# A change to a kernel

A Trainium2 kernel in raw Bass. Each change is traced through the code before it is run; then its result is given, and at the end why.

## The inputs

The reference program's inputs, by name, type and shape:

~~~text
x: float32 [1250, 512]
src: int32 [20000]
dst: int32 [20000]
L0_gnn_adj_norm_sp: float32 [1]
L0_gnn_W: float32 [512, 512]
L0_gnn_b: float32 [512]
L0_gnn_gamma: float32 [512]
L0_gnn_beta: float32 [512]
L0_ffn_router_w: float32 [512, 16]
L0_ffn_router_b: float32 [16]
L0_ffn_w1: float32 [16, 512, 256]
L0_ffn_b1: float32 [16, 256]
L0_ffn_w2: float32 [16, 256, 512]
L0_ffn_b2: float32 [16, 512]
L1_gnn_W_qkv: float32 [1536, 512]
L1_gnn_b_qkv: float32 [1536]
L1_gnn_W_ff: float32 [512, 512]
L1_gnn_b_ff: float32 [512]
L1_ffn_ln_scale: float32 [512]
L1_ffn_ln_bias: float32 [512]
L1_ffn_shared_in_w: float32 [2048, 512]
L1_ffn_shared_out_w: float32 [512, 1024]
L1_ffn_shared_out_b: float32 [512]
L1_ffn_expert_in_w: float32 [2048, 512]
L1_ffn_expert_out_weight: float32 [8, 512, 1024]
L1_ffn_expert_out_bias: float32 [8, 512]
L1_ffn_group_gate_w: float32 [2, 512]
L1_ffn_expert_gate_w: float32 [8, 512]
L1_ffn_group_bias: float32 [2]
L1_ffn_expert_bias: float32 [8]
~~~

## The kernel

This version passes the check below. Parts that the changes do not touch are left out, as marked.

~~~python
import numpy as np
import concourse.bass as bass
from concourse import mybir
from contextlib import ExitStack
F32 = mybir.dt.float32
F32R = mybir.dt.float32r
BF16 = mybir.dt.bfloat16
F16 = mybir.dt.float16
U16 = mybir.dt.uint16
I32 = mybir.dt.int32
ALU = mybir.AluOpType
ACT = mybir.ActivationFunctionType
AX = mybir.AxisListType
N = 1250
D = 512
# ... lines 16 to 20 left out
SPANS = [(0, 500), (500, 500), (1000, 250)]
# ... lines 22 to 25 left out
R1, H1 = 16, 256
TOP1 = 4
HEADS, DK = 8, 64
# ... lines 29 to 35 left out
def shared_memory(nc, *tiles):
    with ExitStack() as here:
        return [here.enter_context(nc.sbuf_tensor(n, s, t)) for n, s, t in tiles]
# ... lines 39 to 44 left out
def adjacency_stage(nc, k, d):
    ctx = ExitStack()
    sb = lambda n, s, t: ctx.enter_context(nc.sbuf_tensor(n, s, t))
    pb = lambda n, s, t: ctx.enter_context(nc.psum_tensor(n, s, t))
    sem = lambda n: nc.alloc_semaphore(name=n)
# ... lines 50 to 65 left out
        before = sb("before", [NT, NT], F32)
# ... lines 67 to 361 left out
class NextNorm:
# ... lines 363 to 377 left out
    def scalar(self, nc, k, act, between=None):
        for t in range(NT + 2):
            if between and t:
                between(t - 1)
            if t < NT:
                act.wait_ge(self.moments, t + 1)
                nc.scalar.activation(k.STD[:, t:t + 1], k.MV[:, t, 1:2], ACT.Sqrt, bias=k.EPSC[0:TP, 0:1]).then_inc(self.std, 1)
            if t >= 2:
                act.wait_ge(self.turned, t - 1)
                nc.scalar.activation(k.XT[:, :, (t - 2) * TP:(t - 1) * TP],
                                     self.banks[(t - 2) % len(self.banks)][:, 0:DC * TP].rearrange("p (c n) -> p c n", n=TP),
                                     ACT.Copy).then_inc(self.taken, 1)
# ... lines 390 to 403 left out
def graph_stage(nc, k, d):
    ctx = ExitStack()
    pb = lambda n, s, t: ctx.enter_context(nc.psum_tensor(n, s, t))
    sem = lambda n: nc.alloc_semaphore(name=n)
    with ctx:
        bank = [pb(f"gbank{i}", [128, 512], F32) for i in range(6)]
# ... lines 410 to 423 left out
        squared, std_done, gain, scaled, back_mm, added = sem("squared"), sem("std_done"), sem("gain"), sem("scaled"), sem("back_mm"), sem("added")
        nextnorm = NextNorm(sem, "m", bank[0:4])
        rows_stored, blank, blanked = sem("rows_stored"), sem("blank"), sem("blanked")
        BLANK = ctx.enter_context(nc.sbuf_tensor("BLANK", [128, D], F32))
        with nc.Block() as block:
            @block.sync
            def _(sp):
# ... lines 431 to 433 left out
                for part in (k.f_rows_in[:, 0:D], k.f_rows_in[:, D:H2], k.f_rows_out):
                    sp.dma_start(part.rearrange("(h p) c -> p h c", p=128),
                                 BLANK[:, :].unsqueeze(1).to_broadcast([128, part.shape[0] // 128, D])).then_inc(blanked, 16)
                for t in range(NT):
                    sp.wait_ge(nextnorm.rows, t + 1)
# ... lines 439 to 442 left out
            def _(dve):
                for t in range(NT + 1):
# ... lines 445 to 450 left out
                    if t:
                        dve.wait_ge(logged, t)
                        dve.wait_ge(unlinked, t)
                        nc.vector.tensor_tensor(k.NM[:, t - 1, :], k.NM[:, t - 1, :], LOGC[(t - 1) % 2][:, :],
                                                ALU.subtract).then_inc(mask_done, 1)
# ... lines 456 to 459 left out
                nc.vector.tensor_scalar(TOTAL[:, :], TOTAL[:, :], 1.0 / N, None, ALU.mult).then_inc(total_step, 1)
# ... lines 461 to 463 left out
                nc.vector.tensor_tensor(SHIFT[:, :], k.COLS[:, 0, :], SHIFT[:, :], ALU.subtract).then_inc(total_step, 1)
# ... lines 465 to 481 left out
            def _(act):
# ... lines 483 to 494 left out
                for n in range(3 * DC):
                    f, (c0, w) = n // 3, SPANS[n % 3]
                    act.wait_ge(z_mm, n + 1)
                    nc.scalar.activation(k.ZT[:, f, c0:c0 + w], bank[n % 6][:, 0:w], ACT.Identity, bias=SHIFT[:, f:f + 1]).then_inc(z_taken, 1)
# ... lines 499 to 504 left out
                nc.scalar.activation(VAR[:, :], VAR[:, :], ACT.Sqrt, bias=k.EPSC[:, 0:1], scale=1.0 / N).then_inc(std_done, 1)
                act.wait_ge(gain, 2)
                act.wait_ge(z_taken, 3 * DC)
                def scale(i, f):
                    c0, w = SPANS[i]
                    nc.scalar.activation(k.ZT[:, f, c0:c0 + w], k.ZT[:, f, c0:c0 + w], ACT.Identity, bias=k.COLS[:, 2, f:f + 1],
                                         scale=GAIN[:, f:f + 1]).then_inc(scaled, 1)
# ... lines 512 to 522 left out
            def _(pe):
# ... lines 524 to 551 left out
                def turn_back(t):
                    for i in range(t * TP // 500, (t * TP + TP - 1) // 500 + 1):
                        pe.wait_ge(scaled, DC * (i + 1))
# ... lines 555 to 559 left out
                def route(t):
                    pe.wait_ge(nextnorm.taken, t + 1)
# ... lines 562 to 582 left out
class Sorted:
    def __init__(self, nc, k, ctx, name, experts, top):
        sb = lambda n, s, t: ctx.enter_context(nc.sbuf_tensor(name + n, s, t))
        sem = lambda n: nc.alloc_semaphore(name=name + n)
# ... lines 587 to 631 left out
    def vector(self, nc, dve, places, totals):
# ... lines 633 to 643 left out
        chain(nc.vector.tensor_scalar(self.TAB[:, 0, :], self.TAB[:, 0, :], WHOLE, None, ALU.subtract))
# ... lines 645 to 649 left out
        for i, shift in enumerate((1, 2, 4, 8)):
# ... lines 651 to 676 left out
    def halves(self, engine, e):
        return engine.value_load(self.TABI[0:1, 0, bass.ds(e, 1)], min_val=1, max_val=(N + HALF_ROWS - 1) // HALF_ROWS)
    def base(self, engine, e):
        return engine.value_load(self.TABI[0:1, 1, bass.ds(e, 1)], min_val=0, max_val=halves_max(self.R, self.K) - 1)
    def total(self, engine):
        least = (N * self.K + HALF_ROWS - 1) // HALF_ROWS
        return engine.value_load(self.TABI[0:1, 2, self.R - 1:self.R], min_val=least, max_val=halves_max(self.R, self.K))
def mixture_stage(nc, k, d):
    ctx = ExitStack()
    sb = lambda n, s, t: ctx.enter_context(nc.sbuf_tensor(n, s, t))
    pb = lambda n, s, t: ctx.enter_context(nc.psum_tensor(n, s, t))
    sem = lambda n: nc.alloc_semaphore(name=n)
    HC = H1 // 128
    BACK = 6
# ... lines 691 to 696 stand in the diff
    rows_out = k.rows_out
    with ctx:
        W1 = [sb(f"W1_{p}", [128, DC, H1], F32) for p in range(2)]
        W2 = [sb(f"W2_{p}", [128, HC, D], F32) for p in range(2)]
        B1 = sb("B1", [128, HC, R1], F32)
        BIAS = sb("BIAS", [128, HC, HM], F32)
# ... lines 703 to 727 left out
        GT = sb("GT", [R1, N], F32)
        COL = sb("COL", [TP, 3, NT], F32)
        D1 = Sorted(nc, k, ctx, "m_", R1, TOP1)
        bank = [k.score[:, 512 * i:512 * (i + 1)] for i in range(3)] + [k.turn[:, 512 * i:512 * (i + 1)] for i in range(3)] + [k.message[:, :], k.ff[:, :]]
        ybank, tbank, hbank = bank[0:4], bank[4:6], bank[6:8]
        nextnorm = NextNorm(sem, "a", bank[3:5])
        w_ready = [sem(f"w_ready{p}") for p in range(2)]
# ... lines 735 to 746 left out
        def last_turn(engine, ahead=0):
            least, most = ((n - RING) // RING * RING - ahead for n in ((N * TOP1 + HALF_ROWS - 1) // HALF_ROWS, halves_max(R1, TOP1)))
            return engine.value_load(TURN_I[0:1, bass.ds(ahead // 2, 1)], min_val=least, max_val=most)
        with nc.Block() as block:
            @block.sync
            def _(sp):
                def load_weights(e, p):
                    sp.dma_start(W1[p][:, :, :], w1v[bass.ds(e, 1)].rearrange("o p c h -> p (o c) h")).then_inc(w_ready[p], 16)
                    sp.dma_start(W2[p][:, :, :], w2v[bass.ds(e, 1)].rearrange("o p c f -> p (o c) f")).then_inc(w_ready[p], 16)
# ... lines 756 to 766 left out
                sp.sem_inc(out_stored, 32)
# ... lines 768 to 779 left out
            def _(pool):
# ... lines 781 to 784 left out
                pool.wait_ge(k.bias_in, 48)
                pool.tensor_scalar(k.BQK[0:DK, :], k.BQK[0:DK, :], -SCALE, None, ALU.mult).then_inc(k.scaled, 1)
                pool.wait_ge(k.wqk_in[0], 16)
                pool.tensor_scalar(k.WQK[0][:, :, 0:DK], k.WQK[0][:, :, 0:DK], -SCALE, None, ALU.mult).then_inc(k.scaled, 1)
# ... lines 789 to 794 left out
                for i in range(RING):
                    pool.indirect_dma_start(SLOTS[:, i, :], None, k.rows[:, :],
                                            bass.IndirectOffsetOnAxis(WHO[:, i:i + 1], 0)).then_inc(row_in[i], 16)
                    if i:
                        pool.wait_ge(row_in[i - 1], 16)
                        pool.sem_inc(gathered, 1)
# ... lines 801 to 806 left out
                with pool.Fori(RING, turn, RING) as n:
                    for i in range(RING):
                        pool.wait_ge(current, n + i + 1)
                        pool.sem_inc(passed, 1)
                        pool.tensor_copy(NOW[:, i:i + 1], WHO[:, bass.ds(n + i, 1)]).then_inc(chosen, 1)
                        pool.wait_ge(chosen, n + i - RING + 2)
                        pool.sem_inc(passed, 1)
# ... lines 814 to 816 left out
                        pool.sem_inc(gathered, 1)
                pool.wait_ge(row_in[RING - 1], 4 * turn)
                pool.sem_inc(gathered, 1)
                pool.wait_ge(tail_in, 16 * LAST)
                pool.sem_inc(gathered, LAST + 2)
                pool.wait_ge(bias_added, NT)
                for r in range(TOP1):
                    pool.wait_ge(out_stored, 16 * stored[r] + 32)
                    pool.sem_inc(passed, 1)
                    for t in range(NT):
                        n = NT * r + t
                        if n >= BACK:
# ... lines 829 to 834 stand in the diff
                dve.wait_ge(numbered, 3)
                nc.vector.tensor_copy(COUNT[:, :], COUNT_I[:, :]).then_inc(numbered, 1)
                nc.vector.tensor_copy(TOKEN[:, :], TOKEN_I[:, :]).then_inc(numbered, 1)
                for e in range(R1):
# ... lines 839 to 850 left out
                nc.vector.tensor_tensor(LG[:, :, :], LG[:, :, :], COL[:, 0, :].unsqueeze(2).to_broadcast([TP, NT, R1]),
                                        ALU.subtract).then_inc(shifted, 1)
# ... lines 853 to 868 left out
                nc.vector.tensor_scalar(PLACE[:, 0, :], PLACE[:, 0, :], WHOLE, None, ALU.subtract).then_inc(settled, 1)
# ... lines 870 to 884 left out
                nc.vector.tensor_scalar(TURN[:, :], TURN[:, :], WHOLE, float(RING), ALU.subtract, ALU.mult).then_inc(settled, 1)
# ... lines 886 to 895 left out
                nc.vector.tensor_tensor(OWNER, BEGUN[:, :, 0:R1], BEGUN[:, :, 1:R1 + 1], ALU.subtract).then_inc(settled, 1)
# ... lines 897 to 911 left out
                for r in range(TOP1):
                    for t in range(NT):
# ... lines 914 to 916 left out
                            dve.wait_ge(back_added, n - NT + 1)
                        nc.vector.scalar_tensor_tensor(out=k.X[:, t, :], in0=RES[:, n % BACK, :], scalar=D1.WEIGHT[:, r, t:t + 1],
                                                       in1=k.X[:, t, :], op0=ALU.mult, op1=ALU.add).then_inc(back_added, 1)
                        if r == TOP1 - 1:
# ... lines 921 to 926 stand in the diff
                nc.scalar.activation(D1.GATE[:, :, :], LG[:, :, :], ACT.Exp).then_inc(exped, 1)
                for g, (t0, n) in enumerate(GROUPS):
                    act.wait_ge(gates_turned, g + 1)
                    nc.scalar.activation(GT[:, t0 * TP:(t0 + n) * TP], (hbank + ybank[3:4])[g][0:R1, 0:n * TP], ACT.Copy).then_inc(gates_copied, 1)
# ... lines 931 to 951 left out
                def half(g, rows, which):
                    for h in range(HC):
                        act.wait_ge(hid_mm, HC * g + h + 1)
                        nc.scalar.activation(HID[:, h, :], hbank[h][:, 0:HALF_ROWS], ACT.Relu,
                                             bias=BIAS[:, h, bass.ds(g, 1)]).then_inc(hid_done, 1)
# ... lines 957 to 961 left out
                act.sem_inc(y_copied, 1)
                act.sem_inc(current, RING)
                copy_current(0, SLOTS, slice(0, 1))
                copy_turned(0)
                copy_current(1, SLOTS, slice(1, 2))
                act.wait_ge(settled, OWNED_AT + 3 + 2 * HC)
                with act.Fori(0, ahead) as g:
# ... lines 969 to 975 stand in the diff
                pe.wait_ge(vstep, 11)
                for g, (t0, n) in enumerate(GROUPS):
                    for t in range(n):
                        last = nc.tensor.transpose((hbank + ybank[3:4])[g][0:R1, t * TP:(t + 1) * TP], D1.GATE[:, t0 + t, :], k.IDENT[0:TP, 0:TP])
                    last.then_inc(gates_turned, 1)
                pe.wait_ge(gates_copied, 3)
                def add_bias(t):
                    if 3 <= t < 7:
                        pe.wait_ge(bias_kept, t - 2)
                    bank = (hbank + ybank[0:1])[t % 3] if t < 7 else ybank[t - 6]
                    nc.tensor.matmul(bank[0:TP, :], GT[:, t * TP:(t + 1) * TP], k.B2[:, :], start=True, stop=True).then_inc(bias_mm, 1)
# ... lines 987 to 1004 left out
                with pe.Fori(0, R1 // 2) as u:
                    for p in range(2):
                        halves, base = D1.halves(pe, 2 * u + p), D1.base(pe, 2 * u + p)
                        with pe.Fori(base, base + halves) as g:
                            pe.wait_ge(w_ready[p], 32 * u + 32)
# ... lines 1010 to 1021 left out
                def project_first(t):
                    pe.wait_ge(nextnorm.taken, t + 1)
                    if t == 0:
                        pe.wait_ge(k.wv_in, 16)
                        pe.wait_ge(k.scaled, 2)
                    i = t // 4
                    for c in range(DC):
                        last = nc.tensor.matmul(bank[i][0:TP, 128 * (t % 4):128 * (t % 4 + 1)], k.XT[:, c, t * TP:(t + 1) * TP], k.WV[:, c, :],
                                                start=c == 0, stop=c == DC - 1)
                    if t in (3, 7, 9):
                        last.then_inc(k.v_mm, 1)
                        c0, w = SPANS[i]
                        for c in range(DC):
                            last = nc.tensor.matmul(bank[5 + i][:, 0:w], k.WQK[0][:, c, :], k.XT[:, c, c0:c0 + w], start=c == 0, stop=c == DC - 1)
                        last.then_inc(k.proj_mm, 1)
                nextnorm.tensor(nc, k, pe, project_first)
def load_projections(sp, k, d):
    sp.dma_start(k.BQK[:, :], d["qk_b"]).then_inc(k.bias_in, 16)
    sp.dma_start(k.BV[:, :], d["v_b"].rearrange("(a n) -> a n", a=1).to_broadcast([TP, D])).then_inc(k.bias_in, 16)
    sp.dma_start(k.BFF[:, :], d["ff_b"].rearrange("(a n) -> a n", a=1).to_broadcast([TP, D])).then_inc(k.bias_in, 16)
# ... lines 1042 to 1044 left out
def attention_stage(nc, k, d):
    ctx = ExitStack()
    sb = lambda n, s, t: ctx.enter_context(nc.sbuf_tensor(n, s, t))
    pb = lambda n, s, t: ctx.enter_context(nc.psum_tensor(n, s, t))
    sem = lambda n: nc.alloc_semaphore(name="t_" + n)
    UNITS = HEADS * NT
    UP, DOWN = slice(0, DK), slice(DK, 2 * DK)
# ... lines 1052 to 1055 left out
    LAST = HEADS * PLACE - 1 + OUT
    PREPARED = [LAST - 8, LAST - 7, LAST - 5, LAST - 3]
    def unit(s, stage):
        g, t = divmod(s - stage, PLACE)
# ... lines 1060 to 1068 stand in the diff
        PTL = [sb(f"PTL{p}", [TP, NT, 2 * TP], F32R) for p in range(2)]
        MTH = [sb(f"MTH{p}", [128, 2 * TP], F32R) for p in range(2)]
        MTL = [sb(f"MTL{p}", [128, 2 * TP], F32R) for p in range(2)]
        WFF = sb("WFF", [128, D], F32)
# ... lines 1073 to 1076 left out
        DEN = sb("DEN", [TP, UNITS], F32)
        score, turn, message, ff = k.score, k.turn, k.message, k.ff
        zeroed_scaled = sem("zeroed_scaled")
        bff_added = sem("bff_added")
# ... lines 1081 to 1087 stand in the diff
        den_step = sem("den_step")
        ff_mm, ff_scaled = sem("ff_mm"), sem("ff_scaled")
        out_added = [sem(f"out_added{p}") for p in range(2)]
        pt = lambda part, u, t0, n: part[u // 2 % 2][:, t0:t0 + n, TP * (u % 2):TP * (u % 2 + 1)]
        turn_tile = lambda t: turn[0:TP, 512 * (t // 4) + TP * (t % 4):512 * (t // 4) + TP * (t % 4 + 1)]
        def projected(g, i, half, w):
            bank = (turn[:, 1024:1536], message, ff)[i] if g == 0 else score[:, 512 * i:512 * (i + 1)]
            return bank[half, 0:w]
# ... lines 1096 to 1099 left out
        def pt_tiles(part, u, t0, n):
            nb = (n + 3) // 4
            return pt(part, u, t0, n).rearrange("p (b t) n -> p b t n", b=nb)
        with nc.Block() as block:
            @block.sync
            def _(sp):
                def load_ff(g):
                    for half in (UP, DOWN):
                        sp.dma_start(WFF[half, :], d["ff_w"][DK * g:DK * (g + 1), :]).then_inc(wff_in, 16)
                load_ff(0)
                for g in range(HEADS):
# ... lines 1111 to 1114 left out
                    if g + 2 < HEADS:
                        sp.wait_ge(proj_mm, 3 * g + 3)
# ... lines 1117 to 1120 left out
                sp.wait_ge(proj_mm, 3 * HEADS)
                for j, row in enumerate((d["ln_scale"], d["ln_bias"])):
# ... lines 1123 to 1126 left out
                for h in range(2):
                    if h:
                        sp.wait_ge(masked, UNITS - NT + 3)
                    for q in range(2):
                        c0 = H2 * q + 512 * h
# ... lines 1132 to 1138 stand in the diff
                        pool.wait_ge(out_added[u % 2], 16 * ((u - NT) // 2 + 1))
                    pool.dma_start(k.X[:, u % NT, :], OUTS[u % 2][:, :], accum_op=ALU.add).then_inc(out_added[u % 2], 16)
                for g in range(HEADS):
                    if g:
                        pool.wait_ge(k.wqk_in[g % 2], 16 * (g // 2 + 1))
                        pool.wait_ge(zeroed_scaled, g)
                        if g == 1:
                            pool.wait_ge(bff_added, NT)
                        pool.tensor_scalar(k.WQK[g % 2][:, :, UP], k.WQK[g % 2][:, :, UP], -SCALE, None, ALU.mult).then_inc(zeroed_scaled, 1)
                    if g == 0:
                        pool.wait_ge(zeroed_scaled, 1)
# ... lines 1150 to 1157 left out
            def _(dve):
                dve.wait_ge(k.bias_in, 48)
                dve.wait_ge(k.scaled, 2)
                def v_bias(j):
                    for i, (t0, n) in enumerate(GROUPS):
# ... lines 1163 to 1167 left out
                def qk_rest(g, spans):
                    for i in spans:
                        c0, w = SPANS[i]
                        dve.wait_ge(qk_high, 9 * g + 3 * i + 3)
                        nc.vector.scalar_tensor_tensor(out=Q[DOWN, c0:c0 + w], in0=projected(g, i, UP, w), scalar=BQK[UP, g:g + 1],
                                                       in1=Q[UP, c0:c0 + w], op0=ALU.add, op1=ALU.subtract).then_inc(qk_low, 1)
                        nc.vector.scalar_tensor_tensor(out=KLOW[UP, c0:c0 + w], in0=projected(g, i, DOWN, w), scalar=BQK[DOWN, g:g + 1],
                                                       in1=KHIGH[DOWN, c0:c0 + w], op0=ALU.add, op1=ALU.subtract).then_inc(qk_low, 1)
# ... lines 1176 to 1187 left out
                def message_rest(p):
# ... lines 1189 to 1191 left out
                    nc.vector.tensor_tensor(MTL[p % 2][:, :], message[:, 0:2 * TP], MTH[p % 2][:, :], ALU.subtract).then_inc(msg_low, 1)
                def prob_rest(u):
                    if u >= 4:
                        dve.wait_ge(msg_mm, u // 2 - 1)
                    for i, (t0, n) in enumerate(HALVES):
                        dve.wait_ge(prob_high, 2 * u + i + 1)
                        nc.vector.tensor_tensor(pt_tiles(PTL, u, t0, n), turn_tiles(t0, n), pt_tiles(k.PTH, u, t0, n),
                                                ALU.subtract).then_inc(prob_low, 1)
                def ff_rest(g):
# ... lines 1201 to 1203 left out
                    nc.vector.tensor_tensor(WFFL[g % 2][:, :], WFF[:, :], WFFH[g % 2][:, :], ALU.subtract).then_inc(wff_low, 1)
                def v_rest(j):
# ... lines 1206 to 1208 left out
                    for h in range(2):
                        last = nc.vector.tensor_tensor(VS[:, :, h, DOWN], V[:, :, DK * h:DK * (h + 1)], VS[:, :, h, UP], ALU.subtract)
# ... lines 1211 to 1222 left out
                def expert_low(i):
                    dve.wait_ge(k.wex_high, i + 1)
                    nc.vector.tensor_tensor(k.WEXLOW[:, i // 2, i % 2, :, :], k.WEX[:, i // 2, i % 2, :, :], k.WEXHIGH[:, i // 2, i % 2, :, :],
                                            ALU.subtract).then_inc(k.wex_low, 1)
                for s in range(LAST + 1):
# ... lines 1228 to 1240 left out
                        message_rest(u // 2)
                    if s in PREPARED:
                        expert_low(PREPARED.index(s))
# ... lines 1244 to 1250 stand in the diff
                        if t == 4 and g % 2 == 0:
                            v_rest(g // 2)
            @block.scalar
            def _(act):
                act.wait_ge(k.bias_in, 48)
                act.wait_ge(k.scaled, 2)
                def qk_first(g, spans):
                    for i in spans:
                        c0, w = SPANS[i]
                        act.wait_ge(proj_mm, 3 * g + i + 1)
                        nc.scalar.activation(Q[UP, c0:c0 + w], projected(g, i, UP, w), ACT.Identity, bias=BQK[UP, g:g + 1]).then_inc(qk_high, 1)
                        for half in (DOWN, UP):
                            nc.scalar.activation(KHIGH[half, c0:c0 + w], projected(g, i, DOWN, w), ACT.Identity,
                                                 bias=BQK[DOWN, g:g + 1]).then_inc(qk_high, 1)
                def exponent(u):
                    act.wait_ge(masked, u + 1)
                    nc.scalar.activation(PROB[u % 3][:, :], PROB[u % 3][:, :], ACT.Exp, bias=TOP[:, u:u + 1], scale=-1.0,
# ... lines 1268 to 1279 left out
                def prob_first(u):
                    if u >= 4:
                        act.wait_ge(msg_mm, u // 2 - 1)
                    for i, (t0, n) in enumerate(HALVES):
# ... lines 1284 to 1290 left out
                def v_first(j):
# ... lines 1292 to 1294 left out
                    for h in range(2):
                        nc.scalar.activation(VS[:, :, h, UP], V[:, :, DK * h:DK * (h + 1)], ACT.Copy).then_inc(v_high, 1)
# ... lines 1297 to 1300 left out
                for s in range(LAST + 1):
# ... lines 1302 to 1306 left out
                        scale_out(u)
                    u = unit(s, MESSAGE)
                    if u is not None and u % 2 == 0:
                        message_first(u // 2)
# ... lines 1311 to 1317 stand in the diff
                        if t == 4 and g % 2 == 0:
                            v_first(g // 2)
                    if s in PREPARED:
                        expert_high(PREPARED.index(s))
                act.wait_ge(k.moments, NT // 2)
                nc.scalar.activation(k.STD[:, 0:NT // 2], k.MV[:, 0:NT // 2, 1], ACT.Sqrt, bias=k.EPSQ[0:TP, 0:1], scale=1.0 + EPS).then_inc(k.std, 1)
            @block.tensor
            def _(pe):
# ... lines 1326 to 1335 left out
                def project_qk(g, spans):
                    pe.wait_ge(zeroed_scaled, g + 1)
                    pe.wait_ge(masked, NT * g)
                    for i in spans:
                        c0, w = SPANS[i]
                        if g % 2 == 0:
                            pe.wait_ge(v_biased, 3 * (g // 2) + i + 1)
                        for c in range(DC):
                            last = nc.tensor.matmul(score[:, 512 * i:512 * i + w], k.WQK[g % 2][:, c, :], k.XT[:, c, c0:c0 + w],
                                                    start=c == 0, stop=c == DC - 1)
                        last.then_inc(proj_mm, 1)
                def scores(u):
                    g, t = divmod(u, NT)
                    if t == 0:
                        pe.wait_ge(qk_high, 9 * g + 9)
                        pe.wait_ge(qk_low, 6 * g + 6)
                        if g == 0:
                            pe.wait_ge(zeroed_scaled, 1)
# ... lines 1354 to 1356 left out
                    for c0, w in SPANS:
                        col = c0 * 256 // 250
                        for part, K in enumerate((KHIGH, KLOW)):
                            last = nc.tensor.matmul(blocks5(score[0:TP, col:col + w * 256 // 250]), Q[:, t * TP:(t + 1) * TP],
                                                    five(K[:, c0:c0 + w]), start=part == 0, stop=part == 1)
                    last.then_inc(score_mm, 1)
                def out(u):
# ... lines 1364 to 1368 left out
                    mine = slice(TP * (u % 2), TP * (u % 2 + 1))
# ... lines 1370 to 1410 left out
def feedforward_stage(nc, k, d):
    ctx = ExitStack()
    sb = lambda n, s, t: ctx.enter_context(nc.sbuf_tensor(n, s, t))
    pb = lambda n, s, t: ctx.enter_context(nc.psum_tensor(n, s, t))
    sem = lambda n: nc.alloc_semaphore(name=n)
    HC = H2 // 128
# ... lines 1417 to 1425 left out
    with ctx:
# ... lines 1427 to 1459 left out
        bank = [pb(f"fbank{i}", [128, 512], F32) for i in range(6)]
# ... lines 1461 to 1465 left out
        bias_in, lower_done = sem("f_bias_in"), sem("f_lower")
# ... lines 1467 to 1475 left out
        shared_high, shared_low, first_high, first_low, late_high, late_low = sem("shared_high"), sem("shared_low"), sem("first_high"), sem("first_low"), sem("late_high"), sem("late_low")
# ... lines 1477 to 1483 left out
        half = lambda h: slice(HC // 2 * h, HC // 2 * (h + 1))
# ... lines 1485 to 1490 left out
        with nc.Block() as block:
            @block.sync
            def _(sp):
# ... lines 1494 to 1496 left out
                sp.dma_start(EB[0:R2, :], d["expert_out_b"]).then_inc(bias_in, 16)
                sp.dma_start(EB[R2:R2 + 1, :], d["shared_out_b"].rearrange("(a n) -> a n", a=1)).then_inc(bias_in, 16)
# ... lines 1499 to 1515 left out
                sp.sem_inc(out_stored, 32)
# ... lines 1517 to 1535 left out
            def _(pool):
# ... lines 1537 to 1541 left out
                for h in range(2):
                    pool.dma_start(WRAW[:, half(h), :], woutv[1][:, half(h), :]).then_inc(raw_in[h], 16)
# ... lines 1544 to 1551 left out
                for h in range(2):
                    pool.wait_ge(w_low, h + 1)
                    pool.dma_start(WRAW[:, half(h), :], woutv[2][:, half(h), :]).then_inc(raw_in[h], 16)
                for e in range(1, R2):
                    if e == 1:
                        pool.wait_ge(ex_mm, 2 * ER)
                    else:
                        pool.wait_ge(y_mm, ends[e - 2])
                        pool.sem_inc(passed, 1)
                    for h in range(2):
                        pool.wait_ge(raw_in[h], 16 * (e + 1))
                        pool.tensor_copy(WHIGH[e % 2][:, half(h), :], WRAW[:, half(h), :]).then_inc(w_high, 1)
                        pool.wait_ge(w_high, 2 * e + h + 1)
                        pool.tensor_tensor(WLOW[e % 2][:, half(h), :], WRAW[:, half(h), :], WHIGH[e % 2][:, half(h), :],
                                           ALU.subtract).then_inc(w_low, 1)
                        pool.wait_ge(w_low, 2 * e + h + 1)
                        if e + 1 < R2:
                            pool.dma_start(WRAW[:, half(h), :], woutv[e + 2][:, half(h), :]).then_inc(raw_in[h], 16)
                pool.memset(CT, 1.0).then_inc(ones_done, 1)
                pool.wait_ge(out_stored, 16 * ends[R2 - 1] + 32)
                pool.sem_inc(passed, 1)
                for q in range(2):
                    pool.wait_ge(slots_in[q], 16 * ends[R2 - 1] + 32)
                    pool.sem_inc(passed, 1)
                    pool.wait_ge(slots_low[q], ends[R2 - 1] + 1)
                    pool.sem_inc(passed, 1)
# ... lines 1578 to 1584 left out
            def _(dve):
# ... lines 1586 to 1593 left out
                def low_rows(t):
                    dve.wait_ge(x_high, t + 1)
                    dve.wait_ge(logit_mm, t + 1)
                    nc.vector.tensor_tensor(XLOW[:, :, t * TP:(t + 1) * TP], XT[:, :, t * TP:(t + 1) * TP],
                                            XHIGH[:, :, t * TP:(t + 1) * TP], ALU.subtract).then_inc(x_low, 1)
                def centre(t):
                    if t >= ROWS:
                        dve.wait_ge(turned, t - ROWS + 1)
                    nc.vector.scalar_tensor_tensor(out=XN[:, t % ROWS, :], in0=k.X[:, t, :], scalar=k.MV[:, t, 0:1], in1=k.LNROWS[:, 0, :],
                                                   op0=ALU.subtract, op1=ALU.mult).then_inc(centred, 1)
# ... lines 1604 to 1608 left out
                def invert(part):
                    dve.wait_ge(k.std, part + 1)
# ... lines 1611 to 1730 left out
                def split_first(j):
                    dve.wait_ge(first_high, j + 1)
                    nc.vector.tensor_tensor(HIDLOW[:, j, :], HIDFIRST[:, j, :], HIDHIGH[:, j, :], ALU.subtract).then_inc(first_low, 1)
                def split_weights(part):
                    dve.wait_ge(shared_high, part + 1)
                    nc.vector.tensor_tensor(SHAREDLOW[:, :, :], WSHARED[:, :, :], SHAREDHIGH[:, :, :], ALU.subtract).then_inc(shared_low, 1)
                def late_rows(j):
                    for i, (c0, w) in enumerate(SPANS):
# ... lines 1739 to 1741 left out
                        nc.vector.tensor_tensor(SILU[m % 2][:, 0:w], SILU[m % 2][:, 0:w], bank[2 * place(m) + 1][:, 0:w], ALU.mult).then_inc(hid_done, 1)
                        dve.wait_ge(late_high, m - 5)
                        nc.vector.tensor_tensor(HIDLOW[:, j % HP, c0:c0 + w], SILU[m % 2][:, 0:w], HIDHIGH[:, j % HP, c0:c0 + w],
                                                ALU.subtract).then_inc(late_low, 1)
                def add_shared(part):
                    for t in range(NT):
                        dve.wait_ge(shared_mm, NT * part + t + 1)
                        nc.vector.tensor_tensor(k.X[:, t, :], k.X[:, t, :], bank[2 + t % 4][0:TP, :], ALU.add).then_inc(shared_added, 1)
# ... lines 1750 to 1767 left out
            def _(act):
# ... lines 1769 to 1774 left out
                nc.scalar.activation(k.STD[:, rest], k.MV[:, rest, 1], ACT.Sqrt, bias=k.EPSQ[0:TP, 0:1], scale=1.0 + EPS).then_inc(k.std, 1)
# ... lines 1776 to 1780 left out
                for m in range(ER):
# ... lines 1782 to 1787 left out
                    nc.scalar.activation(SILU[m % 2][0:TP, :], bank[2 * (m % 3)][0:TP, :], ACT.Silu).then_inc(ex_silu, 1)
# ... lines 1789 to 1794 left out
                def weights_high(e):
                    for h in range(2):
                        act.wait_ge(raw_in[h], 16 * (e + 1))
                        nc.scalar.activation(WHIGH[e % 2][:, half(h), :], WRAW[:, half(h), :], ACT.Copy).then_inc(w_high, 1)
                def shared_rows(j):
                    for i, (c0, w) in enumerate(SPANS):
# ... lines 1801 to 1807 left out
                        nc.scalar.activation(SILU[m % 2][:, 0:w], bank[2 * b][:, 0:w], ACT.Silu).then_inc(silu_done, 1)
# ... lines 1809 to 1812 left out
                def slots_high_part(g, q):
                    act.wait_ge(slots_turned[q], g + 1)
                    nc.scalar.activation(SHIGH[:, half(q), :], bank[q][:, :].rearrange("p (c n) -> p c n", n=128), ACT.Copy).then_inc(slots_high[q], 1)
# ... lines 1816 to 1821 left out
                act.sem_inc(y_copied, 2)
                with act.Fori(0, total) as g:
# ... lines 1824 to 1826 left out
                    act.sem_inc(passed, 1)
                    act.wait_ge(y_mm, g + 1)
                    nc.scalar.activation(OUT[:, bass.ds(g % 2, 1), :], Y[:, bass.ds(g % 2, 1), :], ACT.Copy).then_inc(y_copied, 1)
                def late_rows(j):
                    for i, (c0, w) in enumerate(SPANS):
# ... lines 1832 to 1837 left out
                        nc.scalar.activation(SILU[m % 2][:, 0:w], bank[2 * place(m)][:, 0:w], ACT.Silu).then_inc(silu_done, 1)
                        act.wait_ge(hid_done, m + 1)
                        nc.scalar.activation(HIDHIGH[:, j % HP, c0:c0 + w], SILU[m % 2][:, 0:w], ACT.Copy).then_inc(late_high, 1)
                def split_weights(part):
                    act.wait_ge(shared_in, 16 * (part + 1))
# ... lines 1843 to 1847 left out
                for j in range(2):
                    nc.scalar.activation(HIDHIGH[:, j, :], HIDFIRST[:, j, :], ACT.Copy).then_inc(first_high, 1)
                for j in range(2, HC):
# ... lines 1851 to 1855 left out
                    if j == HP - 1:
                        act.wait_ge(ones_done, 1)
                        for g, (t0, n) in enumerate(GROUPS):
                            act.wait_ge(cnt_turned, g + 1)
                            nc.scalar.activation(CT[0:R2, t0 * TP:(t0 + n) * TP], (bank[0:2] + [Y[:, 0, :]])[g][0:R2, 0:n * TP], ACT.Copy).then_inc(cnt_copied, 1)
            @block.tensor
            def _(pe):
# ... lines 1863 to 1956 left out
                def shared_out(part):
                    pe.wait_ge(shared_low, part + 1)
                    for t in range(NT):
                        pe.wait_ge(late_low, 3 * HP * (part + 1) - 6 - 2 + t * TP // 500 if t * TP < 1000 else 3 * HP * (part + 1) - 6)
                        if t < 4:
                            pe.wait_ge(hid_done, 3 * HP * (part + 1) - 1 + t // 2)
                        if NT * part + t >= 4:
                            pe.wait_ge(shared_added, NT * part + t - 3)
# ... lines 1965 to 1975 left out
                pe.wait_ge(bias_in, 32)
# ... lines 1977 to 1988 left out
def program(nc, d):
    with ExitStack() as ctx:
        sb = lambda n, s, t: ctx.enter_context(nc.sbuf_tensor(n, s, t))
# ... lines 1992 to 1998 left out
        k.rows = nc.dram_tensor("m_rows", (N, D), F32, kind="Internal").ap()
# ... lines 2000 to 2005 left out
        k.wqk_in = [ctx.enter_context(nc.semaphore(f"wqk_in{p}")) for p in range(2)]
        k.wv_in = ctx.enter_context(nc.semaphore("wv_in"))
        k.wex_in = [ctx.enter_context(nc.semaphore(f"wex_in{h}")) for h in range(H2 // 512)]
        k.wex_high, k.wex_low, k.scale_in, k.gate_in = (ctx.enter_context(nc.semaphore(n)) for n in ("wex_high", "wex_low", "f_scale_in", "f_gate_in"))
        k.bias_in, k.scaled, k.v_mm, k.proj_mm = (ctx.enter_context(nc.semaphore(n)) for n in ("t_bias_in", "t_scaled", "t_v_mm", "t_proj_mm"))
        k.stats, k.moments, k.std = (ctx.enter_context(nc.semaphore(n)) for n in ("f_stats", "f_moments", "f_std"))
        k.WEX, k.WEXHIGH = shared_memory(nc, gap("before_wex", NT * D), ("WEX", [128, H2 // 512, 2, DC, 512], F32), ("WEXHIGH", [128, H2 // 512, 2, DC, 512], F32R))[1:]
        k.WEXLOW = shared_memory(nc, gap("before_low", NT * D), ("WEXLOW", [128, H2 // 512, 2, DC, 512], F32R))[1]
        with ExitStack() as graph:
            with ExitStack() as rows:
                k.XN = rows.enter_context(nc.sbuf_tensor("XN", [TP, NT, D], F32))
            k.PTH = [graph.enter_context(nc.sbuf_tensor(f"PTH{p}", [TP, NT, 2 * TP], F32R)) for p in range(2)]
            graph.enter_context(nc.sbuf_tensor("rows_end", [TP, NT * D - 4 * NT * TP], F32))
            k.XT = graph.enter_context(nc.sbuf_tensor("XT", [128, DC, N], F32))
            k.NM = graph.enter_context(nc.sbuf_tensor("NM", [TP, NT, N], F32))
            k.RW = graph.enter_context(nc.sbuf_tensor("RW", [128, DC, R1], F32))
            k.RB = graph.enter_context(nc.sbuf_tensor("RB", [TP, R1], F32))
            k.LG = graph.enter_context(nc.sbuf_tensor("LG", [TP, NT, R1], F32))
            k.B2 = graph.enter_context(nc.sbuf_tensor("B2", [R1, D], F32))
            with ExitStack() as gnn:
                k.ZT, = shared_memory(nc, ("ZT", [128, DC, N], F32))
                k.AT = gnn.enter_context(nc.sbuf_tensor("AT", [TP, NT, N], F32))
# ... lines 2028 to 2035 left out
            k.LNROWS, k.GW, k.GB = shared_memory(nc, ("LNROWS", [TP, 2, D], F32), ("GW", [128, DC, G2 + R2], F32), ("GB", [TP, G2 + R2], F32))
            k.WQK = [graph.enter_context(nc.sbuf_tensor(f"WQK{p}", [128, DC, 128], F32)) for p in range(2)]
            k.WV = graph.enter_context(nc.sbuf_tensor("WV", [128, DC, 128], F32))
            k.BQK = graph.enter_context(nc.sbuf_tensor("BQK", [128, HEADS], F32))
            k.BV = graph.enter_context(nc.sbuf_tensor("BV", [TP, D], F32))
# ... lines 2041 to 2046 stand in the diff
            for first, last in runs(used):
                nc.gpsimd.sem_clear(range(first, last + 1))
            attention_stage(nc, k, d)
            nc.extend_free_semaphores(used)
        feedforward_stage(nc, k, d)
def layout(nc, inputs):
# ... lines 2053 to 2060 left out
    wqkv = inputs["L1_gnn_W_qkv"].reshape(3, HEADS, DK, D)
    bqkv = inputs["L1_gnn_b_qkv"].reshape(3, HEADS, DK)
    arrays |= {
        "qk_w": wqkv[0:2].transpose(1, 3, 0, 2).reshape(HEADS, D, 2 * DK), "v_w": wqkv[2].reshape(D, D).T,
        "qk_b": bqkv[0:2].transpose(0, 2, 1).reshape(2 * DK, HEADS), "v_b": bqkv[2].reshape(D),
# ... lines 2066 to 2080 left out
    d["out"] = nc.dram_tensor("out", (N, D), F32, kind="ExternalOutput").ap()
# ... lines 2082 to 2091 left out
~~~

## The check

Each version is built for the chip and then run in the instruction-level simulator with its race detector on. The run must end, and the outputs must be finite and agree with the reference within bounds. A version can fail by a data race, a semaphore race, a deadlock, NaN or inf, wrong values, a read of memory that it has not written, or a refusal by the build. The simulator fills memory that was never written with NaN and refuses most reads of bytes that still belong to an earlier tile.

## Change 1, to the kernel above

~~~diff
--- before.py
+++ after.py
@@ -691,6 +691,7 @@
     HM = halves_max(R1, TOP1) + 5
     RING = 4
     LAST = 7
+    UP, DOWN = slice(0, DK), slice(DK, 2 * DK)
     PLACED_AT = 2 * R1 - 1
     TURN_AT = PLACED_AT + 4
     OWNED_AT = TURN_AT + 5
@@ -829,6 +830,9 @@
                             pool.wait_ge(back_added, n - BACK + 1)
                         pool.indirect_dma_start(RES[:, n % BACK, :], None, rows_out[0:halves_max(R1, TOP1) * HALF_ROWS, :],
                                                 bass.IndirectOffsetOnAxis(D1.INDEX[:, r, t:t + 1], 0)).then_inc(back_in[n % BACK], 16)
+                for p in range(2):
+                    pool.wait_ge(w_ready[p], 16 * R1)
+                pool.memset(k.KLOW[DOWN, :].bitcast(F32), 0.0).then_inc(k.klow_zeroed, 1)
             @block.vector
             def _(dve):
                 dve.sem_inc(vstep, 5)
@@ -921,6 +925,14 @@
                             dve.wait_ge(back_added, n + 1)
                             nextnorm.vector(nc, k, dve, t)
                 nextnorm.vector(nc, k, dve, NT)
+                dve.wait_ge(k.bias_in, 48)
+                dve.wait_ge(k.scaled, 2)
+                for i, (c0, w) in enumerate(SPANS):
+                    dve.wait_ge(k.qk_high, 3 * i + 3)
+                    nc.vector.scalar_tensor_tensor(out=k.Q[DOWN, c0:c0 + w], in0=bank[5 + i][UP, 0:w], scalar=k.BQK[UP, 0:1],
+                                                   in1=k.Q[UP, c0:c0 + w], op0=ALU.add, op1=ALU.subtract).then_inc(k.qk_low, 1)
+                    nc.vector.scalar_tensor_tensor(out=k.KLOW[UP, c0:c0 + w], in0=bank[5 + i][DOWN, 0:w], scalar=k.BQK[DOWN, 0:1],
+                                                   in1=k.KHIGH[DOWN, c0:c0 + w], op0=ALU.add, op1=ALU.subtract).then_inc(k.qk_low, 1)
             @block.scalar
             def _(act):
                 act.wait_ge(shifted, 1)
@@ -969,7 +981,26 @@
                     half(g, SLOTS, bass.ds((g + 2) % RING, 1))
                 with act.Fori(ahead, total) as g:
                     half(g, TAIL, bass.ds((g - ahead) % LAST, 1))
-                nextnorm.scalar(nc, k, act)
+                def first_high(i, part):
+                    c0, w = SPANS[i]
+                    if part == 0:
+                        act.wait_ge(k.proj_mm, i + 1)
+                        nc.scalar.activation(k.Q[UP, c0:c0 + w], bank[5 + i][UP, 0:w], ACT.Identity, bias=k.BQK[UP, 0:1]).then_inc(k.qk_high, 1)
+                    else:
+                        half = (DOWN, UP)[part - 1]
+                        nc.scalar.activation(k.KHIGH[half, c0:c0 + w], bank[5 + i][DOWN, 0:w], ACT.Identity,
+                                             bias=k.BQK[DOWN, 0:1]).then_inc(k.qk_high, 1)
+                def first_span(t):
+                    if t >= 8:
+                        first_high(0, t - 8)
+                for p in range(2):
+                    act.wait_ge(w_ready[p], 16 * R1)
+                act.wait_ge(k.bias_in, 48)
+                act.wait_ge(k.scaled, 2)
+                nextnorm.scalar(nc, k, act, first_span)
+                for i in (1, 2):
+                    for part in range(3):
+                        first_high(i, part)
             @block.tensor
             def _(pe):
                 D1.tensor(nc, pe, k, tbank[0], tbank[1])
@@ -1060,9 +1091,9 @@
         return NT * g + t - 2 if 0 <= g < HEADS and t >= 2 else None
     with ctx:
         BQK, BV, BFF = k.BQK, k.BV, k.BFF
-        Q = sb("Q", [128, N], F32R)
-        KHIGH = sb("KHIGH", [128, N], F32R)
-        KLOW = sb("KLOW", [128, N], F32R)
+        for name in ("q_room", "khigh_room", "klow_room"):
+            sb(name, [128, N], F32)
+        Q, KHIGH, KLOW = k.Q, k.KHIGH, k.KLOW
         V = sb("V", [TP, NT, 128], F32)
         VS = sb("VS", [TP, NT, 2, 2 * DK], F32R)
         PROB = [sb(f"PROB{p}", [TP, N], F32) for p in range(3)]
@@ -1081,7 +1112,7 @@
         wff_in, wff_high, wff_low = sem("wff_in"), sem("wff_high"), sem("wff_low")
         v_mm, proj_mm = k.v_mm, k.proj_mm
         v_biased, v_high, v_low = sem("v_biased"), sem("v_high"), sem("v_low")
-        qk_high, qk_low = sem("qk_high"), sem("qk_low")
+        qk_high, qk_low = k.qk_high, k.qk_low
         score_mm, masked, exped = sem("score_mm"), sem("masked"), sem("exped")
         turned, prob_high, prob_low = sem("turned"), sem("prob_high"), sem("prob_low")
         msg_mm, msg_high, msg_low = sem("msg_mm"), sem("msg_high"), sem("msg_low")
@@ -1132,7 +1163,8 @@
                         sp.dma_start(k.WEX[:, h, q, :, :], d["in_w"][1, :, c0:c0 + 512].rearrange("(c p) f -> p c f", p=128)).then_inc(k.wex_in[h], 16)
             @block.gpsimd
             def _(pool):
-                pool.memset(KLOW[DOWN, :].bitcast(F32), 0.0).then_inc(zeroed_scaled, 1)
+                pool.wait_ge(k.klow_zeroed, 1)
+                pool.sem_inc(zeroed_scaled, 1)
                 def add_out(u):
                     pool.wait_ge(ff_scaled, u + 1)
                     if u >= NT:
@@ -1244,7 +1276,7 @@
                     if g < HEADS:
                         if t == 0 and g % 2 == 0:
                             v_bias(g // 2)
-                        if t < 2:
+                        if g and t < 2:
                             qk_rest(g, SHARES[t])
                         if t == 3:
                             ff_rest(g)
@@ -1311,7 +1343,7 @@
                     if unit(s, MASK) is not None:
                         exponent(unit(s, MASK))
                     if g < HEADS:
-                        if t < 2:
+                        if g and t < 2:
                             qk_first(g, SHARES[t])
                         if t == 3:
                             ff_first(g)
@@ -2041,6 +2073,8 @@
             k.BFF = graph.enter_context(nc.sbuf_tensor("BFF", [TP, D], F32))
             k.score, k.turn, k.message, k.ff = (graph.enter_context(nc.psum_tensor(n, [128, w], F32))
                                                 for n, w in (("score", 1536), ("turn", 1536), ("message", 512), ("ff", 512)))
+            k.Q, k.KHIGH, k.KLOW = shared_memory(nc, ("Q", [128, N], F32R), ("KHIGH", [128, N], F32R), ("KLOW", [128, N], F32R))
+            k.qk_high, k.qk_low, k.klow_zeroed = (graph.enter_context(nc.semaphore(n)) for n in ("t_qk_high", "t_qk_low", "t_klow_zeroed"))
             before = nc.snapshot_sems()
             mixture_stage(nc, k, d)
             used = sorted(nc.allocated_since(before))
~~~

### Trace

1. Hunks in order.
- Mixture gains `UP, DOWN`, partition halves 0:64 and 64:128.
- Mixture Pool: waits on `w_ready[p]`, a memset of `k.KLOW[DOWN]`, and an increment of `k.klow_zeroed`.
- Mixture DVE: waits on `k.bias_in` and `k.scaled`, then six `scalar_tensor_tensor` from `bank[5 + i]` into `k.Q[DOWN]` and `k.KLOW[UP]`, raising `k.qk_low`.
- Mixture ACT: `first_high`, `first_span`, waits on `w_ready`, and nine activations into `k.Q[UP]` and `k.KHIGH`, raising `k.qk_high`.
- Attention: three room tensors replace Q, KHIGH and KLOW; its two semaphores now come from `k`; the Pool memset becomes a wait and a `sem_inc`; `qk_rest` and `qk_first` skip g = 0.
- Program: the three tensors through `shared_memory`, and three semaphores entered in `graph`.

2. Addresses. `shared_memory` leaves its ExitStack on return, so Q, KHIGH and KLOW name bytes that are free again. Each is 1250 * 4 = 5000 B per partition, 15000 B in all from the top of the stack. Nothing printed is allocated between that point and either stage's first SBUF tensor. Attention's first `sb` calls are `q_room`, `khigh_room` and `klow_room`, with the same shapes and 4-byte size, so they reserve the same bytes and `V` starts after them. The match holds as far as the printed lines show.

3. What mixture has there. W1_0 and W1_1 are 4 * 256 * 4 = 4096 B each, W2_0 and W2_1 are 2 * 512 * 4 = 4096 B each: 16384 B. Q lies over W1_0 and part of W1_1, KHIGH over W1_1 and W2_0, KLOW (10000 to 15000) over W2_0 and W2_1. Even with padding to 32 B the end is 15072, so `B1` is not touched. The hazards are therefore weight DMAs and PE reads of weights.

4. Are the weight loads over? `load_weights` gives two increments of 16 per expert; 16 experts over two slots are 8 * 32 = 256 per `w_ready[p]`. The new wait is `16 * R1` = 256. PE's last trip u = 7 waits 32 * 7 + 32 = 256, so this is the full count. The Trainium skill's DMA page says only the full count means that all data landed, and that is what ACT and Pool wait for. DVE has no such wait, but its first write follows `qk_high` >= 3, raised by ACT after the waits.

5. Are PE's weight reads over? ACT's first write waits `k.proj_mm` >= 1. That increment hangs on a matmul behind the expert loop, and the TensorE page states that matmuls start and complete in program order. DVE inherits this through `qk_high`. Pool does not wait on `proj_mm`; it has passed `out_stored` for r = 3, whose stores follow the copies of the expert products. How `stored[3]` is formed is left out; the gathers for the last rank need the last expert's rows, and `back_added` >= 34 at n = 39 stands behind them. A shortfall cannot be read from the printed lines.

6. Banks. `bank[5]` is turn[1024:1536], `bank[6]` message, `bank[7]` ff: exactly `projected(0, i, ...)`. PE writes bank 5 at t = 3, bank 6 at t = 7, bank 7 at t = 9. `nextnorm` uses banks 3 and 4, V uses 0 to 2. Could ACT and DVE read one bank together? For i = 0 DVE waits `qk_high` >= 3, after all three ACT reads of bank 5; for i = 1, 6; for i = 2, 9. No common access to a bank remains.

7. ACT interleaving. `scalar` runs t = 0..11 and calls `between(t - 1)`, so `first_span` gets 0..10 and acts on 8, 9, 10: parts 0, 1, 2 of span 0. The tail then does spans 1 and 2, nine increments in all. Is a deadlock possible at `between(8)`? ACT has by then issued std for tiles 0..8 and taken for tiles 0..6, while PE's `project_first(3)` needs `taken` >= 4. PE can transpose up to tile 8 with the two banks free, so any lag up to five tiles is harmless; the order inside `NextNorm.tensor` is left out. The tail needs `proj_mm` 2 and 3, with all ten tiles taken. `w_ready` is awaited after all halves are processed, and SP's last loads do not depend on ACT's later work. No cycle appears.

8. Operands. Each DVE instruction has one PSUM tensor and one SBUF tensor, within the rule of one PSUM tensor input. `in1` and `scalar` share a start quadrant: Q[UP] with BQK[UP], KHIGH[DOWN] with BQK[DOWN]. ACT reads PSUM and writes 4-byte F32R in SBUF. Pool's memset is SBUF only. `half` inside `first_high` is local, so the outer function `half`, used earlier, is unharmed. `k.bias_in` 48 is already reached in this stage, as Pool awaits it; `k.scaled` 2 likewise.

9. Attention counts. `scores` at u = 0 wants `qk_high` 9 and `qk_low` 6; mixture gives 9 and 3 * 2 = 6. At g = 1, `qk_rest` waits 9 + 3 = 12 and ACT continues from 9. `zeroed_scaled` still gets its first 1 from Pool, now after `klow_zeroed`. KLOW[DOWN] and KLOW[UP] are written by different engines but on disjoint partitions. The removed reads of turn, message and ff precede the block end, so attention's PE cannot meet them.

10. Clearing. `before` is taken after the three semaphores exist, so `used` does not hold them and `sem_clear` leaves 9, 6 and 1 alone.

11. Life of the semaphores. The three are entered in `graph`, which closes before `feedforward_stage`, while other `k` semaphores, such as `k.bias_in` and `k.scaled`, sit in `ctx`. At closing they hold 9 * 8 = 72, 6 * 8 = 48 and 1. If their numbers were handed out again uncleared, a feedforward wait could pass early. Whether leaving `nc.semaphore` clears, and which number is handed out next, is in no printed line, and the Trainium skill does not say. This stays an open risk, not a finding.

12. Weighing. No fault follows from the printed lines. The riskiest new access is the write of Q, KHIGH and KLOW over the expert weights, closed by `act.wait_ge(w_ready[p], 16 * R1)` together with `act.wait_ge(k.proj_mm, i + 1)`. Pool's memset rests on the `out_stored` wait, and the semaphore lifetime of step 11 lowers the confidence most. The forecast is a pass.

Verdict before the run: it passes the check (chance of passing: 66 in 100).

### Result

The version passed the check.

## Why change 1 passed

A near version failed with a data race:

~~~text
PsumBankConflict: PSUM bank conflict (core 0): Activation READ(turn) and the earlier DVE READ(turn) both use PSUM bank 5, partitions 64-95, and nothing orders them: the earlier instruction is DVE instruction #699 and engine Activation is only synchronized with DVE instructions through #697.
[cut]
~~~

From that version to this one:

~~~diff
--- before.py
+++ after.py
@@ -999,5 +999,4 @@
                 act.wait_ge(k.scaled, 2)
                 nextnorm.scalar(nc, k, act, first_span)
-                first_high(0, 2)
                 for i in (1, 2):
                     for part in range(3):
~~~

The easiest place to break is bank 5, the third bank of `turn`. ACT reads it for span 0 in three parts, and then DVE reads the same bank. `first_span` gets 0 to 10 from `between(t - 1)` and acts on 8, 9 and 10, so parts 0, 1 and 2 are all issued inside `nextnorm.scalar`. They bring `k.qk_high` to 3. `dve.wait_ge(k.qk_high, 3 * i + 3)` then releases DVE after ACT's last read of that bank. Spans 1 and 2 use banks 6 and 7 and reach 6 and 9.

The near version kept `first_high(0, 2)` after `nextnorm.scalar(nc, k, act, first_span)`. That line is the only difference, so part 2 ran twice. The second run reads `bank[5][DOWN]` when the count may already be 3 and DVE is free to read the same half. `first_high` waits only on `k.proj_mm`, and only in part 0; no wait of ACT covers DVE's reads of this bank. The message fits: Activation READ(turn) against DVE READ(turn), bank 5, partitions 64-95, with Activation synchronized only through #697 while the DVE read is #699. That #699 is the `KLOW` instruction is likely; the message does not name it.

The deciding rule comes from the message and the Trainium skill's PSUM page: two engines must not access one bank and quadrant at once, two reads included.

The trace in hindsight. The forecast was right. Step 6 decided it: for span 0, DVE's wait for 3 comes after all three ACT reads of bank 5, which needs step 7's count of parts at 8, 9 and 10. Steps 5, 7 and 11 rested partly on left-out lines: how `stored[3]` is formed, the order inside `NextNorm.tensor`, and what leaving `nc.semaphore` does. The pass settles these doubts for the simulated run only: no race on the Pool memset, no deadlock and no semaphore race was reported. It settles nothing about the chip.

To carry over. When PSUM reads are moved into a per-tile callback, list the indices it receives and check that every part is issued exactly once, before the count that releases another engine onto the same bank.
